# A change to a kernel

A Trainium2 kernel in Tile for eight cores. Each change is traced through the code before it is run; then its result is given, and at the end why.

## The inputs

From the reference program:

~~~python
kernel_name = 'mk_conv_seq_d1_conv_nhwc256_a1ae2d'
~~~

The reference program's inputs, by name, type and shape, before any split over the cores:

~~~text
x: bfloat16 [8, 80, 80, 256]
L0_conv_decay_h: bfloat16 [8, 80, 80]
L0_conv_decay_w: bfloat16 [8, 80, 80]
L0_conv_qkv_w: bfloat16 [256, 768]
L0_conv_qkv_b: bfloat16 [768]
L0_conv_proj_w: bfloat16 [256, 256]
L0_conv_proj_b: bfloat16 [256]
L0_conv_ln1_g: bfloat16 [256]
L0_conv_ln1_b: bfloat16 [256]
L0_conv_ln2_g: bfloat16 [256]
L0_conv_ln2_b: bfloat16 [256]
L0_conv_ffn_w1: bfloat16 [256, 512]
L0_conv_ffn_b1: bfloat16 [512]
L0_conv_ffn_w2: bfloat16 [512, 256]
L0_conv_ffn_b2: bfloat16 [256]
L0_conv_gamma: bfloat16 [256]
~~~

## The kernel

This version passes the check below.

~~~python
from contextlib import ExitStack
import concourse.bass as bass
import concourse.tile as tile
from concourse import mybir
from concourse.libnrt import PhysicalAddress
from concourse.replica_groups import get_cc_xor_peer_info
BF = mybir.dt.bfloat16
F32 = mybir.dt.float32
ALU = mybir.AluOpType
ACTF = mybir.ActivationFunctionType
ENG = mybir.EngineType
H = 80
C = 256
NH = 8
NG = 10
GR = 8
GT = GR * H
NT = GT // 128
EPS = 1e-5
NS = 3
ND = 7 - NS
def input_shard_spec():
    return {"x": (("core_a", "core_b", "hbm"), None, None, None)}
def kernel(tc, ins, outs):
    nc = tc.nc
    x = ins["x"]
    out = outs[0]
    p_ = lambda k: ins["L0_conv_" + k]
    xscr = nc.dram_tensor("xscr", [NG, GT, C], BF)
    vscr = nc.dram_tensor("vscr", [H * H, C], BF)
    recv = [nc.dram_tensor(f"recv{g}", [1 + ND, GT, C], BF) for g in range(NG)]
    own = [nc.dram_tensor(f"own{g}", [GT, C], BF) for g in range(NG)]
    with (
        tc.tile_pool(name="const", bufs=1) as cp,
        tc.tile_pool(name="big", bufs=1) as bp,
        ExitStack() as es,
    ):
        xp = es.enter_context(tc.tile_pool(name="xin", bufs=8))
        xs = {}
        def load_x(g):
            xs[g] = xp.tile([128, NT, C], BF, name="xin")
            nc.sync.dma_start(out=xs[g][:], in_=x[0, g * GR:(g + 1) * GR, :, :].flatten()
                              .rearrange("(j p c) -> p j c", p=128, c=C))
        for g in range(4):
            load_x(g)
        st_cm = tc.tile_pool(name="setup", bufs=1)
        st0 = st_cm.__enter__()
        ps_cm = tc.psum_pool(name="psetup", bufs=2)
        pmm = ps_cm.__enter__()
        ident = cp.tile([128, 128], BF, name="ident")
        idf = st0.tile([128, 128], F32, name="idf")
        nc.gpsimd.memset(idf[:], 1.0)
        nc.gpsimd.affine_select(
            out=idf[:], in_=idf[:], pattern=[[-1, 128]], compare_op=ALU.is_equal,
            fill=0.0, base=0, channel_multiplier=1,
        )
        nc.gpsimd.tensor_copy(ident[:], idf[:])
        wqr = st0.tile([128, 2, 768], BF, name="wqr")
        nc.sync.dma_start(out=wqr[:], in_=p_("qkv_w")[:, :].rearrange("(k p) n -> p k n", p=128))
        vecs = {}
        for nm in ("ln1_g", "ln1_b", "ln2_g", "ln2_b"):
            t = cp.tile([128, 2], BF, name=nm)
            nc.scalar.dma_start(out=t[:], in_=p_(nm)[:].rearrange("(k p) -> p k", p=128))
            vecs[nm] = t
        wpr = st0.tile([128, 2, C], BF, name="wpr")
        nc.sync.dma_start(out=wpr[:], in_=p_("proj_w")[:, :].rearrange("(k p) n -> p k n", p=128))
        w1r = st0.tile([128, 2, 512], BF, name="w1r")
        nc.sync.dma_start(out=w1r[:], in_=p_("ffn_w1")[:, :].rearrange("(k p) n -> p k n", p=128))
        w2 = cp.tile([128, 4, C], BF, name="w2")
        nc.sync.dma_start(out=w2[:], in_=p_("ffn_w2")[:, :].rearrange("(k p) n -> p k n", p=128))
        qkb_in = cp.tile([128, 4], BF, name="qkb_in")
        nc.scalar.dma_start(out=qkb_in[:], in_=p_("qkv_b")[0:512].rearrange("(k p) -> p k", p=128))
        b1_in = cp.tile([128, 4], BF, name="b1_in")
        nc.scalar.dma_start(out=b1_in[:], in_=p_("ffn_b1")[:].rearrange("(k p) -> p k", p=128))
        def bcast(nm, pool, src):
            t = pool.tile([128, C], BF, name=nm)
            nc.scalar.dma_start(out=t[:], in_=src.partition_broadcast(128))
            return t
        vb_in = bcast("vb_in", st0, p_("qkv_b")[512:768])
        pb_in = bcast("pb_in", st0, p_("proj_b")[:])
        gam = bcast("gam", st0, p_("gamma")[:])
        b2 = bcast("b2", cp, p_("ffn_b2")[:])
        wq = cp.tile([128, 2, 768], BF, name="wq")
        w1 = cp.tile([128, 2, 512], BF, name="w1")
        wpj = cp.tile([128, 2, C], BF, name="wpj")
        pb = cp.tile([128, C], BF, name="pb")
        g32 = cp.tile([128, 4], F32, name="g32")
        nc.vector.tensor_copy(g32[:, 0:2], vecs["ln1_g"][:])
        nc.vector.tensor_copy(g32[:, 2:4], vecs["ln2_g"][:])
        for k in range(2):
            nc.vector.tensor_scalar(wq[:, k, :], wqr[:, k, :], g32[:, k:k + 1], None, ALU.mult)
            nc.vector.tensor_scalar(w1[:, k, :], w1r[:, k, :], g32[:, 2 + k:3 + k], None, ALU.mult)
            nc.vector.scalar_tensor_tensor(wpj[:, k, :], wpr[:, k, :], 0.5, gam[:], ALU.mult, ALU.mult)
        nc.vector.tensor_tensor(pb[:], pb_in[:], gam[:], ALU.mult)
        bb = st0.tile([128, 2, 128], BF, name="bb")
        nc.vector.tensor_copy(bb[:], vecs["ln1_b"][:].unsqueeze(2).to_broadcast([128, 2, 128]))
        qkb = cp.tile([128, 4], F32, name="qkb")
        b1 = cp.tile([128, 4], F32, name="b1")
        vb = cp.tile([128, C], F32, name="vb")
        pt = pmm.tile([128, 2, 512], F32, name="pt", tag="mm")
        for m in range(4):
            for k in range(2):
                nc.tensor.matmul(pt[:, 0, m:m + 1], lhsT=wqr[:, k, m * 128:(m + 1) * 128],
                                 rhs=vecs["ln1_b"][:, k:k + 1], start=(k == 0), stop=(k == 1))
        for m in range(4):
            for k in range(2):
                nc.tensor.matmul(pt[:, 1, m:m + 1], lhsT=w1r[:, k, m * 128:(m + 1) * 128],
                                 rhs=vecs["ln2_b"][:, k:k + 1], start=(k == 0), stop=(k == 1))
        nc.vector.tensor_tensor(qkb[:], pt[:, 0, 0:4], qkb_in[:], ALU.add)
        nc.vector.tensor_tensor(b1[:], pt[:, 1, 0:4], b1_in[:], ALU.add)
        pt2 = pmm.tile([128, 2, 512], F32, name="pt2", tag="mm")
        for k in range(2):
            nc.tensor.matmul(pt2[:, 0, 0:C], lhsT=bb[:, k, :], rhs=wqr[:, k, 512:768],
                             start=(k == 0), stop=(k == 1))
        nc.vector.tensor_tensor(vb[:], pt2[:, 0, 0:C], vb_in[:], ALU.add)
        dM, dR = {}, {}
        for nm in ("decay_w", "decay_h"):
            draw = st0.tile([H, NH, H], BF, name=nm + "_raw")
            nc.sync.dma_start(out=draw[:], in_=p_(nm)[:, :, :].rearrange("n h k -> h n k"))
            d = cp.tile([128, 4, H], BF, name=nm + "_M")
            d16 = cp.tile([128, H], BF, name=nm + "_R")
            pd = pmm.tile([128, NH, 128], BF, name="pd", tag="mm")
            for n in range(NH):
                hb = 64 * (n // 4)
                nc.tensor.transpose(pd[hb:hb + 64, n % 4, 0:H], draw[:, n, 0:64], ident[:H, :H],
                                    tile_position=(0, hb))
            dr16 = st0.tile([H, NH, 16], BF, name=nm + "_r16")
            nc.vector.tensor_copy(dr16[:], draw[:, :, 64:80])
            nc.tensor.transpose(pd[:, 4, 0:H], dr16[:].rearrange("q n k -> q (n k)"), ident[:H, :H])
            nc.vector.tensor_copy(d[:], pd[:, 0:4, 0:H])
            nc.vector.tensor_copy(d16[:], pd[:, 4, 0:H])
            dM[nm], dR[nm] = d, d16
        nh = cp.tile([128, NT], F32, name="nh")
        nc.gpsimd.memset(nh[:], -0.5)
        st_cm.__exit__(None, None, None)
        ps_cm.__exit__(None, None, None)
        wp = es.enter_context(tc.tile_pool(name="work", bufs=2))
        sp = es.enter_context(tc.tile_pool(name="small", bufs=3))
        psc = es.enter_context(tc.psum_pool(name="psc", bufs=2))
        pmm = es.enter_context(tc.psum_pool(name="pmm", bufs=4))
        nh = cp.tile([128, NT], F32, name="nh")
        nc.gpsimd.memset(nh[:], -0.5)
        qT = bp.tile([128, 2, H * H], BF, name="qT")
        kT = bp.tile([128, 2, H * H], BF, name="kT")
        oTr = bp.tile([128, 2, H * H], BF, name="oTr")
        NV = 2
        slots = [cp.tile([H, NS, GR * C], BF, name=f"slot{i}") for i in range(2)]
        k16s = [cp.tile([128, 2 * 1088], BF, name=f"k16_{i}") for i in range(2)]
        v16s = [cp.tile([128, 2 * GR, C], BF, name=f"v16_{i}") for i in range(NV)]
        for t in k16s:
            nc.gpsimd.memset(t[:].bitcast(F32), 0.0)
        for t in v16s:
            nc.gpsimd.memset(t[:].rearrange("p a b -> p (a b)").bitcast(F32), 0.0)
        class Stats:
            def __init__(self, src):
                self.src = src
                self.st = sp.tile([128, NT, 6], F32, name="st")
                self.mv = sp.tile([128, NT, 2], F32, name="mv")
            def stats(self, js):
                for j in js:
                    nc.vector.bn_stats(self.st[:, j, :], self.src[:, j, :])
            def finish(self):
                mv = self.mv
                for j in range(NT):
                    nc.vector.bn_aggr(mv[:, j, :], self.st[:, j, :])
                rs = sp.tile([128, NT], F32, name="rs")
                nm = sp.tile([128, NT], F32, name="nm")
                nc.gpsimd.tensor_scalar(rs[:], mv[:, :, 1], EPS, None, ALU.add)
                nc.gpsimd.tensor_tensor(rs[:], rs[:], nh[:], ALU.pow)
                nc.gpsimd.tensor_tensor(nm[:], mv[:, :, 0], rs[:], ALU.mult)
                nc.gpsimd.tensor_scalar(nm[:], nm[:], -1.0, None, ALU.mult)
                return Norm((self.src, rs, nm))
        def ln_all(src):
            t = Stats(src)
            t.stats(range(NT))
            n = t.finish()
            n(range(NT), False)
            return n.z
        class Norm:
            def __init__(self, stats):
                self.src, self.rs, self.nm = stats
                self.z = wp.tile([128, NT, C], BF, name="z")
            def __call__(self, js, act):
                for j in js:
                    if act:
                        nc.scalar.activation(self.z[:, j, :], self.src[:, j, :], ACTF.Identity,
                                             bias=self.nm[:, j:j + 1], scale=self.rs[:, j:j + 1])
                    else:
                        nc.vector.tensor_scalar(self.z[:, j, :], self.src[:, j, :], self.rs[:, j:j + 1],
                                                self.nm[:, j:j + 1], ALU.mult, ALU.add)
        def transposes(z):
            zT = wp.tile([128, 2, GT], BF, name="zT")
            for k in range(2):
                pz = pmm.tile([128, 1024], BF, name="pz", tag="mm")
                for j in range(NT):
                    nc.tensor.transpose(pz[:, j * 128:(j + 1) * 128], z[:, j, k * 128:(k + 1) * 128], ident[:])
                nc.scalar.copy(zT[:, k, :], pz[:, 0:GT])
            return zT
        def chan_major(w, zT, chunks, emit):
            for m, i in chunks:
                ps = pmm.tile([128, 512], F32, name="ps", tag="mm")
                for k in range(2):
                    nc.tensor.matmul(ps[:, 0:320], lhsT=w[:, k, m * 128:(m + 1) * 128],
                                     rhs=zT[:, k, i * 320:(i + 1) * 320], start=(k == 0), stop=(k == 1))
                emit(m, i, ps[:, 0:320])
        TJ = ((0, 2), (2, 2), (4, 1))
        def tok_major(lhs, nk, rhs, chunks, emit):
            for j0, nj in chunks:
                ps = pmm.tile([128, 2, C], F32, name="psv", tag="mm")
                for j in range(nj):
                    for k in range(nk):
                        nc.tensor.matmul(ps[:, j, :], lhsT=lhs[:, k, (j0 + j) * 128:(j0 + j + 1) * 128],
                                         rhs=rhs(k), start=(k == 0), stop=(k == nk - 1))
                emit(j0, nj, ps[:, 0:nj, :])
        def build_k16(t, src):
            v = t[:].rearrange("p (h q) -> p h q", h=2)[:, :, 0:1024].rearrange("p h (s c) -> p h s c", c=128)
            for r in range(4):
                nc.gpsimd.tensor_copy(v[32 * r:32 * r + 32, :, :, 16 * r:16 * r + 16], src[32 * r:32 * r + 32])
        def load_v(vg):
            vm = wp.tile([128, GR, 128], BF, name="vm", bufs=3)
            for half in range(2):
                nc.sync.dma_start(out=vm[64 * half:64 * half + 64], in_=vg[0:64, :, half * 128:half * 128 + 128])
            return vm
        def load_v16(v16, vg, ns):
            for n in range(NH):
                nc.sync.dma_start(out=v16[16 * n:16 * n + 16, 0:ns, 32 * n:32 * n + 32],
                                  in_=vg[64:80, :, 32 * n:32 * n + 32])
        def mask(dst, src, dec, via_act):
            if via_act:
                raw = wp.tile([128, 640], BF, name="raw", bufs=3)
                rv = raw[:].rearrange("p (a b) -> p a b", a=2)
                nc.scalar.copy(rv, src)
                src = rv
            return lambda: nc.vector.tensor_tensor(dst, src.rearrange("p r (s q) -> p r s q", q=H), dec, ALU.mult)
        class Att:
            def __init__(self, kmain, k16, qhalf, dm, dr, vm, v16, evac):
                self.kmain, self.k16, self.qhalf, self.dm, self.dr = kmain, k16, qhalf, dm, dr
                self.vm, self.v16, self.evac = vm, v16, evac
                self.Ps = {}
            def rem(self):
                s16 = psc.tile([128, 2, 512], F32, name="sc")
                for s in range(GR):
                    for half in range(2):
                        nc.tensor.matmul(s16[:, s // 4, (s % 4) * H:(s % 4 + 1) * H],
                                         lhsT=self.k16[:, half * 1024 + s * 128:half * 1024 + (s + 1) * 128],
                                         rhs=self.qhalf(half, s), start=(half == 0), stop=(half == 1))
                self.P16 = wp.tile([128, GR, H], BF, name="P16")
                self.m16 = mask(self.P16[:].rearrange("p (a s) q -> p a s q", a=2), s16[:, :, 0:320],
                     self.dr[:].unsqueeze(1).unsqueeze(1).to_broadcast([128, 2, 4, H]), True)
            def main(self, sub, pair, via_act=True):
                sc = psc.tile([128, 2, 512], F32, name="sc")
                for s in range(4):
                    for r2 in range(2):
                        for half in range(2):
                            r = pair * 2 + r2
                            nc.tensor.matmul(sc[64 * half:64 * half + 64, r2, s * H:(s + 1) * H],
                                             lhsT=self.kmain(half, r, sub * 4 + s),
                                             rhs=self.qhalf(half, sub * 4 + s)[32 * r:32 * r + 32],
                                             start=True, stop=True, tile_position=(32 * r, 64 * half))
                P = wp.tile([128, 2, 4, H], BF, name="P", bufs=8)
                m = mask(P[:], sc[:, :, 0:320],
                     self.dm[:, 2 * pair:2 * pair + 2, :].unsqueeze(2).to_broadcast([128, 2, 4, H]),
                     via_act)
                self.Ps[sub, pair] = P
                return m
            def av16(self, sub):
                self.av = av = [pmm.tile([128, 512], F32, name="av", tag="mm") for _ in range(2)]
                for half in range(2):
                    for s in range(4):
                        nc.tensor.matmul(av[half][:, s * H:(s + 1) * H],
                                         lhsT=self.v16[:, sub * 4 + s, half * 128:half * 128 + 128],
                                             rhs=self.P16[:, sub * 4 + s, :], start=(s == 0), stop=False,
                                             skip_group_check=True)
            def avmain(self, sub):
                av = self.av
                for s in range(4):
                    for r in range(4):
                        for half in range(2):
                            nc.tensor.matmul(av[half][32 * r:32 * r + 32, s * H:(s + 1) * H],
                                                 lhsT=self.vm[64 * half:64 * half + 64, sub * 4 + s, 32 * r:32 * r + 32],
                                                 rhs=self.Ps[sub, r // 2][64 * half:64 * half + 64, r % 2, s, :],
                                                 start=False, stop=(s == 3), tile_position=(64 * half, 32 * r),
                                                 skip_group_check=True)
                for half in range(2):
                    self.evac(sub, half, av[half][:, 0:4 * H])
        def vpart(g, zT, vsb, chunks):
            def emit_v(j0, nj, ps):
                nc.vector.tensor_tensor(vsb[:, j0:j0 + nj, :], ps,
                                        vb[:].unsqueeze(1).to_broadcast([128, nj, C]), ALU.add)
            tok_major(zT, 2, lambda k: wq[:, k, 512:768], chunks, emit_v)
        def vmove(g, vsb):
            t0 = g * GT
            nc.sync.dma_start(out=vscr[t0:t0 + GT, :].rearrange("(j p) c -> p j c", p=128), in_=vsb[:])
            vg = vscr[t0:t0 + GT, :].rearrange("(r w) c -> w r c", w=H)
            vm = load_v(vg)
            v16 = v16s[(g // 2) % 2][:, (g % 2) * GR:(g % 2 + 1) * GR, :]
            load_v16(v16, vg, GR)
            return vm, v16
        def new_x():
            return xp.tile([128, NT, C], BF, name="xin")
        QKC = [(m, i) for m in (2, 3, 0, 1) for i in range(2)]
        def qkpart(g, zT, chunks):
            t0 = g * GT
            def emit_qk(m, i, ps):
                dst = qT if m < 2 else kT
                nc.scalar.activation(dst[:, m % 2, t0 + i * 320:t0 + (i + 1) * 320], ps,
                                     ACTF.Identity, bias=qkb[:, m:m + 1])
            chan_major(wq, zT, chunks, emit_qk)
        def row_k16(g):
            t0 = g * GT
            k16 = k16s[g % 2]
            build_k16(k16, kT[:, :, t0:t0 + GT].rearrange("p h (s k) -> p h s k", k=H)[:, :, :, 64:80])
            return k16
        def row_att(g, vv, k16):
            t0 = g * GT
            def evac_row(sub, half, av):
                nc.scalar.copy(oTr[:, half, t0 + sub * 320:t0 + (sub + 1) * 320], av)
            return Att(
                lambda half, r, s: kT[32 * r:32 * r + 32, half, t0 + s * H:t0 + s * H + 64],
                k16, lambda half, s: qT[:, half, t0 + s * H:t0 + (s + 1) * H],
                dM["decay_w"], dR["decay_w"], *vv, evac_row)
        es.enter_context(tc.manual_schedule(engines={ENG.PE, ENG.Pool, ENG.SP, ENG.Activation, ENG.DVE}))
        zT = transposes(ln_all(xs[0]))
        vsb = new_x()
        vpart(0, zT, vsb, TJ)
        vv = vmove(0, vsb)
        z1 = ln_all(xs[1])
        qkpart(0, zT, QKC)
        k16 = row_k16(0)
        zT = transposes(z1)
        t = Stats(xs[2])
        t.stats(range(NT))
        nz = t.finish()
        for g in range(NG):
            at = row_att(g, vv, k16)
            n1, n2, n3 = g + 1 < NG, g + 2 < NG, g + 3 < NG
            if g + 4 < NG:
                load_x(g + 4)
            vsb = new_x() if n1 else None
            m0 = at.main(0, 0)
            m1 = at.main(0, 1)
            if n1:
                vpart(g + 1, zT, vsb, TJ[0:1])
            m0()
            if n1:
                vpart(g + 1, zT, vsb, TJ[1:2])
            m1()
            if n1:
                qkpart(g + 1, zT, QKC[0:1])
                vpart(g + 1, zT, vsb, TJ[2:3])
                vv = vmove(g + 1, vsb)
            nc.sync.dma_start(out=xscr[g, :, :].rearrange("(h w) c -> h (w c)", h=H),
                              in_=x[0, :, g * GR:(g + 1) * GR, :].rearrange("h w c -> h (w c)"))
            m2 = at.main(1, 0)
            m3 = at.main(1, 1, False)
            if n2:
                nz((0, 1), False)
            m2()
            m3()
            if n1:
                qkpart(g + 1, zT, QKC[1:4])
                k16 = row_k16(g + 1)
            if n2:
                nz((2, 3, 4), False)
            at.rem()
            if n1:
                qkpart(g + 1, zT, QKC[4:6])
            at.m16()
            if n1:
                qkpart(g + 1, zT, QKC[6:7])
            if n3:
                t = Stats(xs[g + 3])
                t.stats(range(NT))
            at.av16(0)
            at.avmain(0)
            if n1:
                qkpart(g + 1, zT, QKC[7:8])
            at.av16(1)
            at.avmain(1)
            if n2:
                zT = transposes(nz.z)
            if n3:
                nz = t.finish()
        xv = x[0, :, :, :]
        kh = kT[:].rearrange("p a (h w) -> p a w h", h=H)
        qh = qT[:].rearrange("p a (h w) -> p a w h", h=H)
        def col_dma(g):
            w0 = g * GR
            xr = xp.tile([128, NT, C], BF, name="xin")
            nc.sync.dma_start(out=xr[:], in_=xscr[g, :, :].rearrange("(j p) c -> p j c", p=128))
            vg = vscr[:, :].rearrange("(h w) c -> h w c", h=H)
            vm = load_v(vg[:, w0:w0 + GR, :])
            v16b = v16s[(g // 2 + 1) % 2]
            if g % 2 == 0:
                load_v16(v16b, vg[:, w0:w0 + 2 * GR, :], 2 * GR)
            return xr, (vm, v16b[:, (g % 2) * GR:(g % 2 + 1) * GR, :])
        def col_load(g, xr, vv):
            w0 = g * GR
            kc = wp.tile([128, 2, GR, 64], BF, name="kc")
            nc.gpsimd.tensor_copy(kc[:], kh[:, :, w0:w0 + GR, 0:64])
            k16 = k16s[g % 2]
            build_k16(k16, kh[:, :, w0:w0 + GR, 64:80])
            return xr, vv, kc, k16
        def col_bias(xr):
            for j in range(NT):
                nc.gpsimd.tensor_tensor(xr[:, j, :], xr[:, j, :], pb[:], ALU.add)
        def col_att(g, ld):
            w0 = g * GR
            xr, vv, kc, k16 = ld
            oT = wp.tile([128, 2, H, GR], BF, name="oT")
            def evac_col(sub, half, av):
                wl = sub * 4
                nc.vector.tensor_tensor(
                    oT[:, half, :, wl:wl + 4].rearrange("p h w -> p w h"),
                    av.rearrange("p (w h) -> p w h", w=4),
                    oTr[:, half, :].rearrange("p (h w) -> p w h", h=H)[:, w0 + wl:w0 + wl + 4, :],
                    ALU.add)
            at = Att(lambda half, r, s: kc[32 * r:32 * r + 32, half, s, :],
                     k16, lambda half, s: qh[:, half, w0 + s, :],
                     dM["decay_h"], dR["decay_h"], *vv, evac_col)
            return at, oT
        class Ffn:
            def __init__(self, g, xb, oT):
                self.g, self.xb, self.oT = g, xb, oT
            def proj(self, chunks):
                xb = self.xb
                oTf = self.oT[:].rearrange("p a h w -> p a (h w)")
                def emit_x2(j0, nj, ps):
                    nc.vector.tensor_tensor(xb[:, j0:j0 + nj, :], ps, xb[:, j0:j0 + nj, :], ALU.add)
                tok_major(oTf, 2, lambda k: wpj[:, k, :], chunks, emit_x2)
            def bias(self):
                nc.vector.tensor_tensor(self.xb[:], self.xb[:], b2[:].unsqueeze(1).to_broadcast([128, NT, C]),
                                        ALU.add)
            def tr(self):
                self.zT = transposes(self.nz.z)
                self.hT = wp.tile([128, 4, GT], BF, name="hT", bufs=2)
            def up(self, chunks):
                def emit_h(m, i, ps):
                    nc.scalar.activation(self.hT[:, m, i * 320:(i + 1) * 320], ps, ACTF.Gelu, bias=b1[:, m:m + 1])
                chan_major(w1, self.zT, chunks, emit_h)
            def down(self, chunks):
                w0 = self.g * GR
                xb = self.xb
                def emit_res(j0, nj, ps):
                    nc.vector.tensor_tensor(xb[:, j0:j0 + nj, :], ps, xb[:, j0:j0 + nj, :], ALU.add)
                tok_major(self.hT, 4, lambda k: w2[:, k, :], chunks, emit_res)
        def free_slot(g, cc):
            i = cc.remote_sem_update_broadcast(cc.sems[NG + g], release=[slots[g % 2][:]])
            return i.ins.remote_sem_inc()
        def exchange(g, res, cc, inc):
            w0 = g * GR
            slot = slots[g % 2]
            if inc:
                cc.wait_inc(cc.sems[NG + g], inc, block_collective=True)
            for arm in tc.SwitchCoreId([ENG.Pool, ENG.SP], n=128):
                rank = arm.logical % 8
                if rank == 0:
                    if g == 0:
                        cc.wait_entry_barrier(synchronizes=[t[:] for t in slots] + [recv[0][:, :, :]])
                    nc.sync.dma_start(out=recv[g][0, :, :].rearrange("(j p) c -> p j c", p=128), in_=res[:])
                    n_inc = sum(
                        get_cc_xor_peer_info(arm.logical + r, r, node_id_4=arm.node_id_4).peer_dma_mask.bit_count()
                        for r in range(1, 8))
                    cc.wait_inc(cc.sems[g], n_inc, acquire=[slot[:], recv[g][:, :, :]])
                    nc.sync.dma_start(
                        out=out[1 + ND:8, :, w0:w0 + GR, :].rearrange("s h w c -> h s (w c)"), in_=slot[:])
                    nc.sync.dma_start(
                        out=out[0:1 + ND, :, w0:w0 + GR, :].rearrange("s h w c -> h s (w c)"),
                        in_=recv[g][:, :, :].rearrange("s (h w) c -> h s (w c)", h=H))
                else:
                    peer = get_cc_xor_peer_info(arm.logical, rank, node_id_4=arm.node_id_4)
                    to = dict(remote_sem=cc.sems[g], pid=peer.peer_pid, routing_id=peer.peer_routing_id,
                              dma_engine_mask=peer.peer_dma_mask)
                    if rank > ND:
                        nc.sync.dma_start(out=own[g][:, :].rearrange("(j p) c -> p j c", p=128), in_=res[:])
                        cc.remote_dma(slot[:, rank - 1 - ND, :], own[g][:, :].rearrange("(h w) c -> h (w c)", h=H), **to)
                    else:
                        cc.remote_dma(recv[g][rank, :, :].rearrange("(j p) c -> p j c", p=128), res[:], **to)
        UP = [(m, i) for m in range(4) for i in range(2)]
        with tc.collective(replica_groups=[list(range(8))], shared_outs=[t[:] for t in slots] + [r_[:, :, :] for r_ in recv], sems=2 * NG) as cc:
            dm = {0: col_dma(0), 1: col_dma(1)}
            ld = {0: col_load(0, *dm[0])}
            F = {}
            for i in range(NG + 3):
                at = p = f = d = None
                if i + 2 < NG:
                    dm[i + 2] = col_dma(i + 2)
                if i < NG:
                    at, oT = col_att(i, ld[i])
                    F[i] = Ffn(i, ld[i][0], oT)
                p, f, d = F.get(i - 1), F.get(i - 2), F.get(i - 3)
                if i + 1 < NG:
                    ld[i + 1] = col_load(i + 1, *dm[i + 1])
                if at:
                    m0 = at.main(0, 0)
                    m1 = at.main(0, 1)
                if f:
                    f.nz((2, 3, 4), True)
                if d:
                    d.down(TJ[0:1])
                if at:
                    m0()
                if p:
                    p.proj(TJ[0:1])
                if at:
                    m1()
                if p:
                    p.proj(TJ[1:2])
                    p.proj(TJ[2:3])
                    t = Stats(p.xb)
                    t.stats((0, 1, 2))
                if f:
                    f.tr()
                if at:
                    m2 = at.main(1, 0)
                    m3 = at.main(1, 1)
                    m2()
                if p:
                    t.stats((3, 4))
                    p.nz = t.finish()
                if at:
                    m3()
                if f:
                    f.bias()
                if d:
                    d.down(TJ[1:2])
                if f:
                    f.up(UP[0:3])
                if at:
                    at.rem()
                if f:
                    f.up(UP[3:5])
                if at:
                    at.m16()
                if d:
                    d.down(TJ[2:3])
                if f:
                    f.up(UP[5:6])
                if at:
                    col_bias(ld[i][0])
                    at.av16(0)
                    at.avmain(0)
                if f:
                    f.up(UP[6:8])
                if p:
                    p.nz((0, 1), True)
                if at:
                    at.av16(1)
                    at.avmain(1)
                if d:
                    exchange(i - 3, d.xb, cc, free_slot(i - 3, cc) if i >= 5 else 0)
~~~

## The check

Each version is built for the chip and then run in the instruction-level simulator with its race detector on. The run must end, and the outputs must be finite and agree with the reference within bounds. A version can fail by a data race, a semaphore race, a deadlock, NaN or inf, wrong values, a read of memory that it has not written, or a refusal by the build. The simulator fills memory that was never written with NaN and refuses most reads of bytes that still belong to an earlier tile. Tile gives a tile its slot at its first write; tiles of one tag take their slots in the order in which the code first writes them, while other ready work may be reordered; a deadlock over slots is found when the kernel is built.

## Change 1, to the kernel above

~~~diff
--- before.py
+++ after.py
@@ -17,7 +17,7 @@
 GT = GR * H
 NT = GT // 128
 EPS = 1e-5
-NS = 3
+NS = 5
 ND = 7 - NS
 def input_shard_spec():
     return {"x": (("core_a", "core_b", "hbm"), None, None, None)}
@@ -26,10 +26,8 @@
     x = ins["x"]
     out = outs[0]
     p_ = lambda k: ins["L0_conv_" + k]
-    xscr = nc.dram_tensor("xscr", [NG, GT, C], BF)
     vscr = nc.dram_tensor("vscr", [H * H, C], BF)
-    recv = [nc.dram_tensor(f"recv{g}", [1 + ND, GT, C], BF) for g in range(NG)]
-    own = [nc.dram_tensor(f"own{g}", [GT, C], BF) for g in range(NG)]
+    recv = [nc.dram_tensor(f"recv{g}", [ND, GT, C], BF) for g in range(NG)]
     with (
         tc.tile_pool(name="const", bufs=1) as cp,
         tc.tile_pool(name="big", bufs=1) as bp,
@@ -39,8 +37,9 @@
         xs = {}
         def load_x(g):
             xs[g] = xp.tile([128, NT, C], BF, name="xin")
-            nc.sync.dma_start(out=xs[g][:], in_=x[0, g * GR:(g + 1) * GR, :, :].flatten()
-                              .rearrange("(j p c) -> p j c", p=128, c=C))
+            src = x[0, :, g * GR:(g + 1) * GR, :].rearrange("(a j) w c -> j w a c", j=NT)
+            for j in range(NT):
+                nc.sync.dma_start(out=xs[g][:, j, :], in_=src[j])
         for g in range(4):
             load_x(g)
         st_cm = tc.tile_pool(name="setup", bufs=1)
@@ -144,7 +143,7 @@
         kT = bp.tile([128, 2, H * H], BF, name="kT")
         oTr = bp.tile([128, 2, H * H], BF, name="oTr")
         NV = 2
-        slots = [cp.tile([H, NS, GR * C], BF, name=f"slot{i}") for i in range(2)]
+        slots = [cp.tile([128, NS, NT * C], BF, name=f"slot{i}") for i in range(2)]
         k16s = [cp.tile([128, 2 * 1088], BF, name=f"k16_{i}") for i in range(2)]
         v16s = [cp.tile([128, 2 * GR, C], BF, name=f"v16_{i}") for i in range(NV)]
         for t in k16s:
@@ -188,13 +187,17 @@
                     else:
                         nc.vector.tensor_scalar(self.z[:, j, :], self.src[:, j, :], self.rs[:, j:j + 1],
                                                 self.nm[:, j:j + 1], ALU.mult, ALU.add)
-        def transposes(z):
+        def transposes(z, natural=False):
             zT = wp.tile([128, 2, GT], BF, name="zT")
             for k in range(2):
                 pz = pmm.tile([128, 1024], BF, name="pz", tag="mm")
                 for j in range(NT):
                     nc.tensor.transpose(pz[:, j * 128:(j + 1) * 128], z[:, j, k * 128:(k + 1) * 128], ident[:])
-                nc.scalar.copy(zT[:, k, :], pz[:, 0:GT])
+                if natural:
+                    nc.scalar.copy(zT[:, k, :].rearrange("c (p j) -> c j p", j=NT),
+                                   pz[:, 0:GT].rearrange("c (j p) -> c j p", p=128))
+                else:
+                    nc.scalar.copy(zT[:, k, :], pz[:, 0:GT])
             return zT
         def chan_major(w, zT, chunks, emit):
             for m, i in chunks:
@@ -204,12 +207,16 @@
                                      rhs=zT[:, k, i * 320:(i + 1) * 320], start=(k == 0), stop=(k == 1))
                 emit(m, i, ps[:, 0:320])
         TJ = ((0, 2), (2, 2), (4, 1))
-        def tok_major(lhs, nk, rhs, chunks, emit):
+        def tok_major(lhs, nk, rhs, chunks, emit, natural=False):
+            def toks(k, j):
+                if natural:
+                    return lhs[:, k, :].rearrange("c (p j) -> c j p", j=NT)[:, j, :]
+                return lhs[:, k, j * 128:(j + 1) * 128]
             for j0, nj in chunks:
                 ps = pmm.tile([128, 2, C], F32, name="psv", tag="mm")
                 for j in range(nj):
                     for k in range(nk):
-                        nc.tensor.matmul(ps[:, j, :], lhsT=lhs[:, k, (j0 + j) * 128:(j0 + j + 1) * 128],
+                        nc.tensor.matmul(ps[:, j, :], lhsT=toks(k, j0 + j),
                                          rhs=rhs(k), start=(k == 0), stop=(k == nk - 1))
                 emit(j0, nj, ps[:, 0:nj, :])
         def build_k16(t, src):
@@ -287,10 +294,10 @@
             def emit_v(j0, nj, ps):
                 nc.vector.tensor_tensor(vsb[:, j0:j0 + nj, :], ps,
                                         vb[:].unsqueeze(1).to_broadcast([128, nj, C]), ALU.add)
-            tok_major(zT, 2, lambda k: wq[:, k, 512:768], chunks, emit_v)
+            tok_major(zT, 2, lambda k: wq[:, k, 512:768], chunks, emit_v, True)
         def vmove(g, vsb):
             t0 = g * GT
-            nc.sync.dma_start(out=vscr[t0:t0 + GT, :].rearrange("(j p) c -> p j c", p=128), in_=vsb[:])
+            nc.sync.dma_start(out=vscr[t0:t0 + GT, :].rearrange("(p j) c -> p j c", p=128), in_=vsb[:])
             vg = vscr[t0:t0 + GT, :].rearrange("(r w) c -> w r c", w=H)
             vm = load_v(vg)
             v16 = v16s[(g // 2) % 2][:, (g % 2) * GR:(g % 2 + 1) * GR, :]
@@ -318,16 +325,16 @@
             return Att(
                 lambda half, r, s: kT[32 * r:32 * r + 32, half, t0 + s * H:t0 + s * H + 64],
                 k16, lambda half, s: qT[:, half, t0 + s * H:t0 + (s + 1) * H],
-                dM["decay_w"], dR["decay_w"], *vv, evac_row)
+                dM["decay_h"], dR["decay_h"], *vv, evac_row)
         es.enter_context(tc.manual_schedule(engines={ENG.PE, ENG.Pool, ENG.SP, ENG.Activation, ENG.DVE}))
-        zT = transposes(ln_all(xs[0]))
+        zT = transposes(ln_all(xs[0]), True)
         vsb = new_x()
         vpart(0, zT, vsb, TJ)
         vv = vmove(0, vsb)
         z1 = ln_all(xs[1])
         qkpart(0, zT, QKC)
         k16 = row_k16(0)
-        zT = transposes(z1)
+        zT = transposes(z1, True)
         t = Stats(xs[2])
         t.stats(range(NT))
         nz = t.finish()
@@ -349,8 +356,6 @@
                 qkpart(g + 1, zT, QKC[0:1])
                 vpart(g + 1, zT, vsb, TJ[2:3])
                 vv = vmove(g + 1, vsb)
-            nc.sync.dma_start(out=xscr[g, :, :].rearrange("(h w) c -> h (w c)", h=H),
-                              in_=x[0, :, g * GR:(g + 1) * GR, :].rearrange("h w c -> h (w c)"))
             m2 = at.main(1, 0)
             m3 = at.main(1, 1, False)
             if n2:
@@ -378,7 +383,7 @@
             at.av16(1)
             at.avmain(1)
             if n2:
-                zT = transposes(nz.z)
+                zT = transposes(nz.z, True)
             if n3:
                 nz = t.finish()
         xv = x[0, :, :, :]
@@ -387,7 +392,8 @@
         def col_dma(g):
             w0 = g * GR
             xr = xp.tile([128, NT, C], BF, name="xin")
-            nc.sync.dma_start(out=xr[:], in_=xscr[g, :, :].rearrange("(j p) c -> p j c", p=128))
+            nc.sync.dma_start(out=xr[:], in_=x[0, w0:w0 + GR, :, :].flatten()
+                              .rearrange("(p j c) -> p j c", p=128, c=C))
             vg = vscr[:, :].rearrange("(h w) c -> h w c", h=H)
             vm = load_v(vg[:, w0:w0 + GR, :])
             v16b = v16s[(g // 2 + 1) % 2]
@@ -407,27 +413,27 @@
         def col_att(g, ld):
             w0 = g * GR
             xr, vv, kc, k16 = ld
-            oT = wp.tile([128, 2, H, GR], BF, name="oT")
+            oT = wp.tile([128, 2, GR, H], BF, name="oT")
             def evac_col(sub, half, av):
                 wl = sub * 4
                 nc.vector.tensor_tensor(
-                    oT[:, half, :, wl:wl + 4].rearrange("p h w -> p w h"),
+                    oT[:, half, wl:wl + 4, :],
                     av.rearrange("p (w h) -> p w h", w=4),
                     oTr[:, half, :].rearrange("p (h w) -> p w h", h=H)[:, w0 + wl:w0 + wl + 4, :],
                     ALU.add)
             at = Att(lambda half, r, s: kc[32 * r:32 * r + 32, half, s, :],
                      k16, lambda half, s: qh[:, half, w0 + s, :],
-                     dM["decay_h"], dR["decay_h"], *vv, evac_col)
+                     dM["decay_w"], dR["decay_w"], *vv, evac_col)
             return at, oT
         class Ffn:
             def __init__(self, g, xb, oT):
                 self.g, self.xb, self.oT = g, xb, oT
             def proj(self, chunks):
                 xb = self.xb
-                oTf = self.oT[:].rearrange("p a h w -> p a (h w)")
+                oTf = self.oT[:].rearrange("p a w h -> p a (w h)")
                 def emit_x2(j0, nj, ps):
                     nc.vector.tensor_tensor(xb[:, j0:j0 + nj, :], ps, xb[:, j0:j0 + nj, :], ALU.add)
-                tok_major(oTf, 2, lambda k: wpj[:, k, :], chunks, emit_x2)
+                tok_major(oTf, 2, lambda k: wpj[:, k, :], chunks, emit_x2, True)
             def bias(self):
                 nc.vector.tensor_tensor(self.xb[:], self.xb[:], b2[:].unsqueeze(1).to_broadcast([128, NT, C]),
                                         ALU.add)
@@ -447,9 +453,10 @@
         def free_slot(g, cc):
             i = cc.remote_sem_update_broadcast(cc.sems[NG + g], release=[slots[g % 2][:]])
             return i.ins.remote_sem_inc()
-        def exchange(g, res, cc, inc):
-            w0 = g * GR
-            slot = slots[g % 2]
+        def group_out(lo, hi, g):
+            return out[lo:hi, g * GR:(g + 1) * GR, :, :].rearrange("s h w c -> s (h w c)").rearrange(
+                "s (p f) -> p s f", p=128)
+        def send(g, res, cc, inc):
             if inc:
                 cc.wait_inc(cc.sems[NG + g], inc, block_collective=True)
             for arm in tc.SwitchCoreId([ENG.Pool, ENG.SP], n=128):
@@ -457,34 +464,39 @@
                 if rank == 0:
                     if g == 0:
                         cc.wait_entry_barrier(synchronizes=[t[:] for t in slots] + [recv[0][:, :, :]])
-                    nc.sync.dma_start(out=recv[g][0, :, :].rearrange("(j p) c -> p j c", p=128), in_=res[:])
-                    n_inc = sum(
-                        get_cc_xor_peer_info(arm.logical + r, r, node_id_4=arm.node_id_4).peer_dma_mask.bit_count()
-                        for r in range(1, 8))
-                    cc.wait_inc(cc.sems[g], n_inc, acquire=[slot[:], recv[g][:, :, :]])
-                    nc.sync.dma_start(
-                        out=out[1 + ND:8, :, w0:w0 + GR, :].rearrange("s h w c -> h s (w c)"), in_=slot[:])
-                    nc.sync.dma_start(
-                        out=out[0:1 + ND, :, w0:w0 + GR, :].rearrange("s h w c -> h s (w c)"),
-                        in_=recv[g][:, :, :].rearrange("s (h w) c -> h s (w c)", h=H))
+                    nc.sync.dma_start(out=group_out(0, 1, g), in_=res[:].rearrange("p j c -> p (j c)").unsqueeze(1))
                 else:
                     peer = get_cc_xor_peer_info(arm.logical, rank, node_id_4=arm.node_id_4)
                     to = dict(remote_sem=cc.sems[g], pid=peer.peer_pid, routing_id=peer.peer_routing_id,
                               dma_engine_mask=peer.peer_dma_mask)
                     if rank > ND:
-                        nc.sync.dma_start(out=own[g][:, :].rearrange("(j p) c -> p j c", p=128), in_=res[:])
-                        cc.remote_dma(slot[:, rank - 1 - ND, :], own[g][:, :].rearrange("(h w) c -> h (w c)", h=H), **to)
+                        cc.remote_dma(slots[g % 2][:, rank - 1 - ND, :], res[:].rearrange("p j c -> p (j c)"), **to)
                     else:
-                        cc.remote_dma(recv[g][rank, :, :].rearrange("(j p) c -> p j c", p=128), res[:], **to)
+                        cc.remote_dma(recv[g][rank - 1, :, :].rearrange("(p j) c -> p (j c)", p=128),
+                                      res[:].rearrange("p j c -> p (j c)"), **to)
+        def collect(g, cc):
+            slot = slots[g % 2]
+            for arm in tc.SwitchCoreId([ENG.Pool, ENG.SP], n=128):
+                if arm.logical % 8 == 0:
+                    n_inc = sum(
+                        get_cc_xor_peer_info(arm.logical + r, r, node_id_4=arm.node_id_4).peer_dma_mask.bit_count()
+                        for r in range(1, 8))
+                    cc.wait_inc(cc.sems[g], n_inc, acquire=[slot[:], recv[g][:, :, :]])
+                    nc.sync.dma_start(out=group_out(1 + ND, 8, g), in_=slot[:])
+                    nc.sync.dma_start(out=group_out(1, 1 + ND, g),
+                                      in_=recv[g][:, :, :].rearrange("s (p j) c -> p s (j c)", p=128))
         UP = [(m, i) for m in range(4) for i in range(2)]
         with tc.collective(replica_groups=[list(range(8))], shared_outs=[t[:] for t in slots] + [r_[:, :, :] for r_ in recv], sems=2 * NG) as cc:
             dm = {0: col_dma(0), 1: col_dma(1)}
             ld = {0: col_load(0, *dm[0])}
             F = {}
+            pend = []
             for i in range(NG + 3):
                 at = p = f = d = None
                 if i + 2 < NG:
                     dm[i + 2] = col_dma(i + 2)
+                while pend:
+                    collect(pend.pop(0), cc)
                 if i < NG:
                     at, oT = col_att(i, ld[i])
                     F[i] = Ffn(i, ld[i][0], oT)
@@ -548,4 +560,8 @@
                     at.av16(1)
                     at.avmain(1)
                 if d:
-                    exchange(i - 3, d.xb, cc, free_slot(i - 3, cc) if i >= 5 else 0)
+                    send(i - 3, d.xb, cc, free_slot(i - 3, cc) if i >= 5 else 0)
+                    pend.append(i - 3)
+                    if i + 2 >= NG:
+                        while pend:
+                            collect(pend.pop(0), cc)
~~~

### Trace

1. Hunks in order.
   - `NS = 5` makes `ND` 2.
   - `xscr` and `own` are removed, and `recv` becomes [2, 640, 256].
   - `load_x` issues five DMAs, one per `j`, from columns of x.
   - `slots` become [128, 5, 1280].
   - `transposes` and `tok_major` gain `natural`.
   - `vpart` is natural, and `vmove` writes `(p j)`.
   - The decay tables swap between the two phases.
   - The xscr DMA is removed, and `col_dma` reads x directly.
   - `oT` becomes [128, 2, GR, H].
   - `exchange` splits into `send` and `collect`, with a `pend` list.

2. Token order in the first phase. `x[0, :, g*8:(g+1)*8, :].rearrange("(a j) w c -> j w a c", j=NT)` has h = 5a + j. Partition p = 16w + a, so p*5 + j = 80w + h. Natural order inside a group is therefore (w, h). For g=0 this covers columns 0 to 7, and for g=9 columns 72 to 79.

3. Does zT follow that order? PSUM column j*128 + p goes to zT column p*5 + j, through views of shape [128, 5, 128] on both sides. `pz` is bf16 and is read by ScalarE, which the Trainium skill's PSUM page allows for any dtype. `chan_major` then reads contiguous 320-token chunks in (w, h) order. `toks(k, j)` picks columns j, j+5, ..., 128 of them, so PSUM row p is token 5p + j and `vsb[p, j]` agrees. A step of 5 elements along dim 1 of lhsT leaves the partition dim alone. The write `vscr ... "(p j) c -> p j c"` matches.

4. Does each phase use the right decay? In the first phase a group has 8 columns of 80 h positions, which needs `decay_h`, and the changed line gives that. In the second phase `kh` and `qh` view the first factor as w and select row h, with 80 w positions, which needs `decay_w`. The two outputs are added in `evac_col`, so swapping their order does not alter the sum.

5. `evac_col`: `oT[:, half, wl:wl+4, :]` is [128, 4, 80], `av` viewed as (w h) is [128, 4, 80], and the `oTr` view is [128, 4, 80]. All index row then w. `oTf` then holds row-major tokens, and proj with natural=True yields [p, j] for token 5p + j. `xr` is x rows w0 to w0+7 flattened as `(p j c)`, the same token. In the FFN, `tr` and `down` both use the j*128 + p order, which closes on itself.

6. Output mapping. `group_out` merges 8 contiguous rows into 163840 elements, giving [128, s, 1280]. Rank 0 fills s=0. Ranks 1 and 2 fill `recv[g][0]` and `recv[g][1]`, collected into 1 to 3. Ranks 3 to 7 fill slots 0 to 4, collected into 3 to 8. No index is left out or repeated.

7. Does moving the collect let a slot be overwritten early? `send(0)` is at i=3 and `collect(0)` at the head of i=4. `free_slot(2)`, which releases slots[0], is at i=5, after the read of slots[0] in program order and tied to it by `release=[slots[g % 2][:]]`. For i=8 (g=5), i + 2 = 10 collects at once, and i=12 collects g=9. For g >= 2, peers sending g wait on `cc.sems[NG + g]`, which core 0 raises before it waits in `collect(g)`. No cycle appears.

8. Removed blocks. `xscr` carried only columns of x, and its reader now reads the input. `own` was a local copy before a remote write; `res` is now the remote source, as it already was on the recv path. `recv[g][0]` no longer holds core 0's result, which goes straight to out. The entry barrier still covers both slots and recv[0]. No read loses its writer.

9. Is the DMA in `load_x` well formed? The destination `xs[g][:, j, :]` is [128, 256] and `src[j]` is [8, 16, 256]. Counts agree at 32768, but the source dims w and a cannot merge (steps 256 and 102400). Every other DMA printed has equal shapes on both sides. Whether the builder splits 128 into 8 x 16 is not shown; this remains a risk.

10. SBUF space in bytes per partition, with padding to 32. Constants:
    - ident 256, w2 2048, b2 512, wq 3072, w1 2048, wpj 1024, pb 512, vb 1024, decays 1280 + 320, for 12096.
    - Ten small tiles at 32 (four vecs, qkb_in, b1_in, g32, qkb, b1, nh) add 320.
    - k16s 8704, v16s 16384.
    - Slots 2 x 12800 = 25600.
    - Sum 63104.

    `big` is 3 x 25600 = 76800, and `xin` is 8 x 2560 = 20480.

11. `work`: z 5120, zT 5120, vm 6144, raw 3840, P16 2560, P 10240, kc 4096, oT 5120, hT 10240, for 52480. `small`: 3 x (128 + 64 + 32 + 32) = 768. The setup pool is closed before `work` opens, so it does not add. Total: 63104 + 76800 + 20480 + 52480 + 768 = 213632.

12. Is that over the limit? The Trainium skill's SBUF page gives 224 KiB active less 16 KiB of descriptor scratch, about 208 KiB, which is 212992. The new total exceeds it by 640. The earlier slots were 2 x 12288 = 24576, so the earlier total was 212608, 384 under the limit, consistent with its passing. The only growth is 1024 bytes from the slots, and no changed tile shrinks. The page says "about", so the exact edge carries some doubt.

13. Weighing. Token order, decay, output mapping and the semaphore protocol all close. Two points remain, both at build time: the pools at 213632 bytes against 212992, and the unequal DMA shapes in `load_x`. The space overrun does not depend on the schedule. The likely outcome is a refusal by the build for lack of SBUF; if the reserve is slightly smaller than 16 KiB and the DMA shapes are balanced, the version would pass.

Verdict before the run: the build refuses it (chance of passing: 38 in 100).

### Result

The version was refused by the build.

~~~text
ValueError: Not enough space for pool "work" with 51.25 kb per partition, max_allocated=0 in MemoryType.SB. There was 51.21875 kb per partition left
Pool allocated at kernel.py:155
~~~

## Trying a fix

Steps 10 to 12 found this. Work's 52480 bytes are the 51.25 kb; 52448 (51.21875) remain, 32 short. Small needs 768 afterwards, so 800 must go. NS = 5 set it off; dropping raw from three buffers to two frees 1280, leaving slots intact.

~~~diff
--- before.py
+++ after.py
@@ -235,5 +235,5 @@
         def mask(dst, src, dec, via_act):
             if via_act:
-                raw = wp.tile([128, 640], BF, name="raw", bufs=3)
+                raw = wp.tile([128, 640], BF, name="raw", bufs=2)
                 rv = raw[:].rearrange("p (a b) -> p a b", a=2)
                 nc.scalar.copy(rv, src)
~~~

Work falls to 51200 bytes; with small's 768 the need is 51968 of 52448. In program order at most two raw tiles await their multiply: m0 and m1 precede main(1, 0), m2 and m3 precede rem, and m16 precedes the next group, so two buffers create no circular wait. The load_x calls were already traced before the refusal, but whether the builder splits 128 into 8 x 16 is still not shown. The new send and collect code has not run yet and is another remaining risk. Chance of passing: 77 in 100.

The patched version passed the check.

The pass confirms the space count and that two `raw` buffers close no wait circle; it does not test the sums to the byte, as 480 bytes stay spare, and the patched version was not run on a chip. The patch cures the fault and keeps the whole change. It gives up one staging buffer, so a third copy waits for the first tile's multiply. `P` with `bufs=7` would also free 1280, untested.

## Why change 1 failed

All SBUF pools open together must fit in the space that the builder grants: that rule comes from the message. The Trainium skill's SBUF page gives the size only as about 208 KiB. Before the change the slots took 2 x 12288 bytes, since a tile of 80 partitions still reserves its bytes on all 128, and 224 bytes were spare; the new slots add 1024.

On a chip. The build refuses this version, so no program exists and nothing reaches a chip.

The trace in hindsight. Steps 10 to 12 decided it: the sums 63104, 52480 and 213632 recount correctly.

Step 12 is false in two figures, both from taking 212992 as the exact limit. "The new total exceeds it by 640": the message implies 212832, so 800. "384 under the limit": 224.

Step 9's doubt, a [128, 256] destination with an [8, 16, 256] source, is settled: the patched version keeps that `load_x`, builds and passes. It also keeps the token order, decay swap, output mapping and slot protocol of steps 2 to 8. Step 12's doubt about the exact edge is settled by the message.

To carry over. When a change adds or enlarges tiles in a nearly full SBUF, add every pool open at the same time in bytes per partition, for each tag its largest tile, padded to 32 bytes, times its buffers, charging a tile of fewer partitions its full row bytes, and treat 208 KiB as approximate, since here the builder granted slightly less.
